# A change to a kernel

A Trainium2 kernel in raw Bass. Each change is traced through the code before it is run; then its result is given, and at the end why.

## The inputs

From the reference program:

~~~python
kernel_name = 'mk_hybrid_d2_jaxref_r4_5d9b63'
~~~

The reference program's inputs, by name, type and shape:

~~~text
L0_attn_a_x: float32 [8, 512, 256]
L0_attn_a_W_q: float32 [256, 256]
L0_attn_a_W_k: float32 [256, 256]
L0_attn_a_W_v: float32 [256, 256]
L0_attn_a_W_o: float32 [256, 256]
L0_attn_a_W_down_kv: float32 [256, 64]
L0_attn_a_W_up_k: float32 [64, 256]
L0_attn_a_W_up_v: float32 [64, 256]
L0_attn_b_Wqkv: float32 [256, 768]
L0_attn_b_Wo: float32 [256, 256]
L0_ffn_Wg: float32 [256, 256]
L0_ffn_bg: float32 [256]
L0_ffn_We: float32 [8, 256, 256]
L0_ffn_be: float32 [8, 256]
L1_attn_a_qkv_w: float32 [768, 256]
L1_attn_a_out_w: float32 [256, 256]
L1_attn_a_out_b: float32 [256]
L1_attn_b_w_dk: float32 [256, 128]
L1_attn_b_b_dk: float32 [128]
L1_attn_b_w_dv: float32 [256, 128]
L1_attn_b_b_dv: float32 [128]
L1_attn_b_w_uk: float32 [128, 256]
L1_attn_b_b_uk: float32 [256]
L1_attn_b_w_uv: float32 [128, 256]
L1_attn_b_b_uv: float32 [256]
L1_attn_b_w_o: float32 [256, 256]
L1_attn_b_b_o: float32 [256]
L1_ffn_Wr: float32 [256, 8]
L1_ffn_W1: float32 [8, 256, 1024]
L1_ffn_W2: float32 [8, 1024, 256]
~~~

## The kernel

This version passes the check below. Parts that the changes do not touch are left out, as marked.

~~~python
from contextlib import ExitStack
import numpy as np
import concourse.bass as bass
from concourse import mybir
F32, BF16 = mybir.dt.float32, mybir.dt.bfloat16
I32, U32 = mybir.dt.int32, mybir.dt.uint32
ALU, ACT, AX = mybir.AluOpType, mybir.ActivationFunctionType, mybir.AxisListType
P = 128
NB, S, D = 8, 512, 256
H, HD = 16, 16
E = 8
F = 1024
T = NB * S
NT = T // P
EPS = 1e-5
def apart(eng, value, held):
    if isinstance(value, int):
        return value
    value = eng.to_reg(value)
    eng.wait_ge(held, 16)
    return value
HALF_TILES = NT // 2
CAP = T // E
HALF_SLOTS = T // 2 + E * P
EXPERT_TILES = HALF_SLOTS // P
CAP_SLOTS = E * CAP
ROW_W, STATS, RSTD_COL, GATE, TOKEN, TOKEN_LAST = D + 8, slice(D, D + 2), D + 2, D + 4, D + 5, D + 6
NO_TOKEN = 1 << 20
# ... lines 29 to 41 stand in the diff
    RING, NQ = 8, NT // 4
    with ExitStack() as ctx:
        def sb(name, shape, dt):
            return ctx.enter_context(nc.sbuf_tensor(f"{g['layer']}_{name}", shape, dt))
        def sem(name):
            return nc.alloc_semaphore(f"{g['layer']}_{name}")
        psT = ctx.enter_context(nc.psum_tensor(f"{g['layer']}_turned", [P, 2, S], F32))
        psL = ctx.enter_context(nc.psum_tensor(f"{g['layer']}_logits_results", [P, 4, S], F32))
        psR = ctx.enter_context(nc.psum_tensor(f"{g['layer']}_ranks", [P, HALF_TILES, E], F32))
        psC = ctx.enter_context(nc.psum_tensor(f"{g['layer']}_totals", [P, HALF_TILES, E], F32))
        wg, bg = sb("wg", [P, 2, D], F32), sb("bg", [P, D], F32)
        we, be = sb("we", [P, 2, E * D], F32), sb("be", [P, E * D], F32)
        nmr = sb("nmr", [P, NT], F32)
        xnT, lg = sb("xnT", [P, 2, 2, S], F32), sb("lg", [P, 4, 2, D], F32)
        top, idx = sb("top", [P, 4, 8], F32), sb("idx", [P, 4, 8], U32)
        ntop, sums = sb("ntop", [P, NT], F32), sb("sums", [P, NT], F32)
        first, low3 = sb("first", [P, NT], U32), sb("low3", [P, HALF_TILES], U32)
        ex = sb("ex", [P, 2, D], F32)
        best, rank = sb("best", [P, HALF_TILES], F32), sb("rank", [P, HALF_TILES], F32)
        ohb = sb("ohb", [P, HALF_TILES, E], BF16)
        tot, inc = sb("tot", [P, E, HALF_TILES], F32), sb("inc", [P, E, HALF_TILES], F32)
        rk = sb("rk", [P, HALF_TILES, E], F32)
        cnt_i, blk, blk_inc = sb("cnt_i", [P, E], I32), sb("blk", [P, E], F32), sb("blk_inc", [P, E], F32)
        past, tef = sb("past", [P, EXPERT_TILES, E], F32), sb("tef", [P, EXPERT_TILES], F32)
        te = [sb(f"te{h}", [P, EXPERT_TILES], I32) for h in range(2)]
        xin, xT = sb("xin", [P, RING, D], F32), sb("xT", [P, 2, 2, P], F32)
        y, st = sb("y", [P, RING, D], F32), sb("st", [P, 4, 6], F32)
        gate_loaded, loaded = sem("gate_in"), sem("weights_in")
        root, rstd_done, xn_ready = sem("root"), sem("rstd_done"), sem("xn_ready")
        n_ready, n_taken = sem("normal_turned"), sem("normal_taken")
        l_ready, l_taken = sem("logits_ready"), sem("logits_taken")
# ... lines 73 to 79 stand in the diff
        block = ctx.enter_context(nc.Block())
        TILES = 2 * EXPERT_TILES
        def place(n):
            return n // EXPERT_TILES, slice(n % EXPERT_TILES * P, n % EXPERT_TILES * P + P)
        def tile_experts(engine, ring):
            half, at = divmod(ring * RING, EXPERT_TILES)
            _, values = nc.values_load_multi_w_load_instructions(te[half][0:1, at:at + RING], engines=[engine], min_val=0,
                                                                 max_val=(E - 1) * D)
            return values
        @block.gpsimd
        def _(pool):
            pool.dma_start(we[:, :, :], ins["we"]).then_inc(loaded, 16)
            pool.dma_start(be[:, :], ins["be"]).then_inc(loaded, 16)
            pool.wait_ge(g["cleared"], 16 * CLEARS)
            for h in range(2):
                pool.wait_ge(slots_ready, h + 1)
                dispatch(pool, g, XN, xe[h], range(HALF_TILES * h, HALF_TILES * h + HALF_TILES), scattered[h],
                         t_taken if h else None)
            for r in range(RING):
                pool.wait_ge(y_stored[r], 16 * (EXPERT_TILES // RING))
            for q in range(NB // 2):
                results.gather(pool, q, y_taken, EXPERT_TILES + 4 * q)
        @block.sync
        def _(sp):
            sp.dma_start(wg[:, :, :], ins["wg"]).then_inc(gate_loaded, 16)
            sp.dma_start(bg[:, :], ins["bg"]).then_inc(gate_loaded, 16)
# ... lines 106 to 112 stand in the diff
            def store(n):
                half, rows = place(n)
                sp.wait_ge(y_taken, n + 1)
                sp.dma_start(ye[half][rows, :], y[:, n % RING, :]).then_inc(y_stored[n % RING], 16)
            for n in range(RING):
                load(n)
            for n in range(TILES):
                store(n)
                if n + RING < TILES:
                    load(n + RING)
            for r in range(RING):
                sp.wait_ge(y_stored[r], 16 * (TILES // RING))
        @block.tensor
        def _(pe):
            def turn_normal(q):
                pe.wait_ge(xn_ready, 4 * q + 4)
                for c in range(2):
                    if q:
                        pe.wait_ge(n_taken, 2 * q + (c - 1))
                    for t in range(4):
                        last = pe.transpose(psT[:, c, t * P:(t + 1) * P], XN[:, 4 * q + t, c * P:(c + 1) * P], ident[:, :])
                    last.then_inc(n_ready, 1)
            def score(q):
                pe.wait_ge(n_taken, 2 * q + 2)
                for pair in range(2):
                    n = 2 * q + pair
                    if n >= 4:
                        pe.wait_ge(l_taken, n - 3)
                    for t in range(2):
                        tok = (2 * pair + t) * P
                        for c in range(2):
                            last = pe.matmul(psL[:, n % 4, t * D:(t + 1) * D], xnT[:, q % 2, c, tok:tok + P], wg[:, c, :],
                                             start=(c == 0), stop=(c == 1))
                    last.then_inc(l_ready, 1)
            def count(h):
                pe.wait_ge(oh_ready, h + 1)
                flat = ohb[:, :, :].rearrange("p t e -> p (t e)")
                pe.matmul(psR[:, :, :].rearrange("p t e -> p (t e)"), g["before"][:, :], flat, start=True,
                          stop=True).then_inc(counted, 1)
                pe.matmul(psC[:, :, :].rearrange("p t e -> p (t e)"), g["ones"][:, :], flat, start=True,
                          stop=True).then_inc(counted, 1)
            def turn(n):
                pe.wait_ge(x_loaded[n % RING], 16 * (n // RING + 1))
                if n >= 2:
                    pe.wait_ge(t_taken, n - 1)
                for c in range(2):
                    last = pe.transpose(psT[:, n % 2, c * P:(c + 1) * P], xin[:, n % RING, c * P:(c + 1) * P], ident[:, :])
                last.then_inc(t_ready, 1)
            def expert(n, at):
                pe.wait_ge(t_taken, n + 1)
                if n >= 2:
                    pe.wait_ge(y_taken, n - 1)
                for c in range(2):
                    last = pe.matmul(psL[:, n % 2, 0:D], xT[:, n % 2, c, :], we[:, c, bass.ds(at, D)], start=(c == 0),
                                     stop=(c == 1))
                last.then_inc(y_ready, 1)
            pe.wait_ge(gate_loaded, 32)
            turn_normal(0)
            for q in range(1, NQ):
                turn_normal(q)
                score(q - 1)
                if q == NQ // 2 + 1:
                    count(0)
            score(NQ - 1)
            pe.wait_ge(l_taken, 2 * NQ)
            count(1)
            pe.wait_ge(loaded, 32)
            turn(0)
            for ring in range(TILES // RING):
                pe.wait_ge(te_ready, ring * RING // EXPERT_TILES + 1)
                at = tile_experts(mybir.EngineType.PE, ring)
                for r in range(RING):
                    n = ring * RING + r
                    if n + 1 < TILES:
                        turn(n + 1)
                    expert(n, at[r])
        @block.scalar
        def _(act):
            act.activation(RSTD[:, 1, :], MV[:, :, 1], ACT.Sqrt, bias=g["eps"][:, :]).then_inc(root, 1)
            def normalise(q):
# ... lines 193 to 229 left out
        def _(dve):
# ... lines 231 to 235 left out
            def over_experts(ap):
                return ap.unsqueeze(2).to_broadcast([P, HALF_TILES, E])
            def over_tiles(ap):
                return ap.unsqueeze(1).to_broadcast([P, HALF_TILES, E])
            def top_logits(q):
                for pair in range(2):
                    n = 2 * q + pair
                    dve.wait_ge(l_ready, n + 1)
                    if n >= 4:
                        dve.wait_ge(exp_done, 2 * n - 6)
                    dve.tensor_tensor(lg[:, n % 4, :, :], psL[:, n % 4, :].rearrange("p (t d) -> p t d", t=2),
                                      bg[:, :].unsqueeze(1).to_broadcast([P, 2, D]), ALU.add).then_inc(l_taken, 1)
                    dve.wait_ge(l_taken, n + 1)
                    for t in range(2):
                        dve.max(top[:, 2 * pair + t, :], lg[:, n % 4, t, :]).then_inc(top_done, 1)
                    dve.wait_ge(top_done, 6 * n + 2)
                    for t in range(2):
                        k = 2 * pair + t
                        i = 4 * q + k
                        dve.max_index(idx[:, k, :], top[:, k, :], lg[:, n % 4, t, :]).then_inc(top_done, 1)
                        dve.tensor_scalar(ntop[:, i:i + 1], top[:, k, 0:1], -1.0, None, ALU.mult).then_inc(top_done, 1)
                dve.wait_ge(top_done, 12 * q + 12)
                dve.tensor_copy(first[:, 4 * q:4 * q + 4], idx[:, :, 0]).then_inc(first_done, 1)
            def slots(h):
                ts = slice(HALF_TILES * h, HALF_TILES * h + HALF_TILES)
                dve.wait_ge(first_done, (h + 1) * NQ // 2)
                link(dve.tensor_scalar(low3[:, :], first[:, ts], E - 1, None, ALU.bitwise_and))
                link(dve.tensor_copy(best[:, :], low3[:, :]))
                dve.tensor_tensor(ohb[:, :, :], over_tiles(con["up8"]), over_experts(best[:, :]), ALU.is_equal).then_inc(
                    oh_ready, 1)
                dve.wait_ge(counted, 2 * h + 2)
                link(dve.tensor_copy(tot[:, :, :], psC[:, :, :].rearrange("p t e -> p e t")))
                link(dve.tensor_tensor_scan(inc[:, :, :].rearrange("p e t -> p (e t)"), con["resets"],
                                            tot[:, :, :].rearrange("p e t -> p (e t)"), 0.0, ALU.mult, ALU.add))
                link(dve.tensor_scalar(cnt_i[:, :], inc[:, :, HALF_TILES - 1], float(P - 1), None, ALU.add))
                link(dve.tensor_scalar(cnt_i[:, :], cnt_i[:, :], P.bit_length() - 1, None, ALU.arith_shift_right))
                link(dve.tensor_copy(blk[:, :], cnt_i[:, :]))
                link(dve.tensor_tensor_scan(blk_inc[:, :], con["ones8"], blk[:, :], 0.0, ALU.mult, ALU.add))
                link(dve.tensor_tensor(blk[:, :], blk_inc[:, :], blk[:, :], ALU.subtract))
                link(dve.tensor_scalar(blk[:, :], blk[:, :], float(P), None, ALU.mult))
                link(dve.tensor_tensor(tot[:, :, :], inc[:, :, :], tot[:, :, :], ALU.subtract))
                link(dve.tensor_tensor(rk[:, :, :], psR[:, :, :], tot[:, :, :].rearrange("p e t -> p t e"), ALU.add))
                link(dve.tensor_tensor(rk[:, :, :], rk[:, :, :], over_tiles(blk[:, :]), ALU.add))
                link(dve.tensor_tensor(rk[:, :, :], rk[:, :, :], ohb[:, :, :], ALU.mult))
                link(dve.tensor_reduce(rank[:, :], rk[:, :, :], AX.X, ALU.add))
                dve.tensor_copy(slot[:, ts], rank[:, :]).then_inc(slots_ready, 1)
                link(dve.tensor_tensor(past[:, :, :], con["tiles"].unsqueeze(2).to_broadcast([P, EXPERT_TILES, E]),
                                       blk_inc[:, :].unsqueeze(1).to_broadcast([P, EXPERT_TILES, E]), ALU.is_ge))
                link(dve.tensor_reduce(tef[:, :], past[:, :, :], AX.X, ALU.add))
                link(dve.tensor_scalar(tef[:, :], tef[:, :], float(E - 1), float(D), ALU.min, ALU.mult))
                dve.tensor_copy(te[h][:, :], tef[:, :]).then_inc(te_ready, 1)
            def result(n, at):
                dve.wait_ge(y_ready, n + 1)
                if n >= RING:
                    dve.wait_ge(y_stored[n % RING], 16 * (n // RING))
                dve.tensor_tensor(y[:, n % RING, :], psL[:, n % 2, 0:D], be[:, bass.ds(at, D)], ALU.add).then_inc(y_taken, 1)
            dve.wait_ge(root, 1)
            dve.reciprocal(RSTD[:, 0, :], RSTD[:, 1, :]).then_inc(rstd_done, 1)
            dve.wait_ge(rstd_done, 1)
            dve.scalar_tensor_tensor(nmr[:, :], MV[:, :, 0], -1.0, RSTD[:, 0, :], ALU.mult, ALU.mult).then_inc(rstd_done, 1)
            dve.wait_ge(gate_loaded, 32)
            for h in range(2):
                for q in range(h * NQ // 2, (h + 1) * NQ // 2):
                    top_logits(q)
                slots(h)
            dve.wait_ge(exp_done, NT)
            link(dve.reciprocal(weight[:, :], sums[:, :]))
            dve.wait_ge(loaded, 32)
            for ring in range(TILES // RING):
                dve.wait_ge(te_ready, ring * RING // EXPERT_TILES + 1)
                at = tile_experts(mybir.EngineType.DVE, ring)
                for r in range(RING):
                    n = ring * RING + r
                    result(n, at[r])
                    if n >= TILES - RING and r % 2 == 1:
                        results.add(dve, r // 2, st)
class Results:
    capacity = False
    def __init__(self, nc, g):
        self.g, self.first_batch = g, NB // 2
        layer = g["layer"]
        self.gathered = [nc.alloc_semaphore(f"{layer}_gathered{q}") for q in range(NB)]
        self.scaled, self.added, self.stats, self.aggregated = (
            nc.alloc_semaphore(f"{layer}_{n}") for n in ("scaled", "added", "stats", "aggregated"))
    def gather(self, pool, q, paced_by=None, start=0):
        g = self.g
# ... lines 322 to 327 stand in the diff
    def scale(self, act, q):
        g = self.g
        act.wait_ge(self.gathered[q], 64)
        for i in range(4 * q, 4 * q + 4):
            act.activation(g["XN"][:, i, :], g["XN"][:, i, :], ACT.Relu, scale=g["weight"][:, i:i + 1]).then_inc(
                self.scaled, 1)
    def add(self, dve, q, st):
        g = self.g
        X, XN = g["X"], g["XN"]
        for t in range(4):
            i = 4 * q + t
            dve.wait_ge(self.scaled, 4 * q + t + 1)
            dve.tensor_tensor(X[:, i, :], X[:, i, :], XN[:, i, :], ALU.add).then_inc(self.added, 1)
        for t in range(4):
            dve.wait_ge(self.added, 4 * q + t + 1)
            dve.bn_stats(st[:, t, :], X[:, 4 * q + t, :]).then_inc(self.stats, 1)
        for t in range(4):
            dve.wait_ge(self.stats, 4 * q + t + 1)
            dve.bn_aggr(g["MV"][:, 4 * q + t, :], st[:, t, :]).then_inc(self.aggregated, 1)
class Rows:
    capacity, first_batch = True, 0
    def __init__(self, nc, g):
        self.g = g
        self.loaded = [nc.alloc_semaphore(f"{g['layer']}_rows_loaded{q}") for q in range(NB)]
    def load(self, sp, q):
        rows = self.g["next_rows"][4 * q * P:(4 * q + 4) * P, :].rearrange("(t p) d -> p t d", p=P)
        sp.dma_start(self.g["rows"][:, 4 * q:4 * q + 4, 0:D + 2], rows).then_inc(self.loaded[q], 16)
def routed_large(nc, g, ins, last_layer):
    X, XN, slot, rows = g["X"], g["XN"], g["slot"], g["rows"]
    token = TOKEN_LAST if last_layer else TOKEN
    to = ins["out"] if last_layer else g["next_rows"]
    WIDTH = D if last_layer else D + 2
    MV, RSTD, con = g["MV"], g["RSTD"], g["con"]
    GT = RANK_TILES
    FC = F // P
    QT = CAP // P
    with ExitStack() as ctx:
        def sb(name, shape, dt):
            return ctx.enter_context(nc.sbuf_tensor(f"{g['layer']}x_{name}", shape, dt))
        def sem(name):
            return nc.alloc_semaphore(f"{g['layer']}x_{name}")
        psT = ctx.enter_context(nc.psum_tensor(f"{g['layer']}x_turned", [P, 2, S], F32))
        psH = ctx.enter_context(nc.psum_tensor(f"{g['layer']}x_inner", [P, 2, S], F32))
        psY = ctx.enter_context(nc.psum_tensor(f"{g['layer']}x_logits_results", [P, 2, S], F32))
        psR = ctx.enter_context(nc.psum_tensor(f"{g['layer']}x_ranks", [P, GT, E], F32))
        psC = ctx.enter_context(nc.psum_tensor(f"{g['layer']}x_totals", [P, GT, E], F32))
        wg, xnT = sb("wg", [P, 2, E], F32), sb("xnT", [P, 2, 2, S], F32)
        lg, rk = sb("lg", [P, NT, E], F32), sb("rk", [P, GT, E], F32)
        over = sb("over", [P, GT, E], F32)
        ohb = sb("ohb", [P, GT, E], BF16)
        tot, inc = sb("tot", [P, E, GT + 1], F32), sb("inc", [P, E, GT + 1], F32)
        top, best, base, rank, keep, sums = (sb(n, [P, NT], F32) for n in ("top", "best", "base", "rank", "keep", "sums"))
        w1, w2 = sb("w1", [P, 2, 2, F], F32), sb("w2", [P, 2, FC, D], F32)
        xin, xT = sb("xin", [P, 2, QT, ROW_W], F32), sb("xT", [P, 2, 2, S], F32)
# ... lines 382 to 388 stand in the diff
        oh_ready, counted, steps = sem("one_hot_ready"), sem("counted"), sem("steps")
        shifted, exp_done, gated = sem("shifted"), sem("exp_done"), sem("gated")
        w_loaded = [sem(f"w_loaded{i}") for i in range(2)]
        x_loaded = [sem(f"x_loaded{i}") for i in range(2)]
        sent = [sem(f"sent{i}") for i in range(2)]
        kept, xnn_ready = sem("kept"), sem("tokens_normal")
        y_added, y_stats, y_done = sem("y_added"), sem("y_stats"), sem("y_done")
        t_ready, t_taken = sem("t_ready"), sem("t_taken")
        h_ready, y_ready = sem("h_ready"), sem("y_ready")
        h_even, h_odd = sem("h_even_taken"), sem("h_odd_taken")
        block = ctx.enter_context(nc.Block())
        @block.gpsimd
        def _(pool):
# ... lines 402 to 408 stand in the diff
                    pool.wait_ge(y_added if last_layer else y_done, e * QT + (t + 1))
                    pool.indirect_dma_start(
                        out=to, out_offset=bass.IndirectOffsetOnAxis(ap=xin[:, e % 2, t, token:token + 1].bitcast(I32), axis=0),
                        in_=y[:, e % 2, t, 0:WIDTH], in_offset=None, bounds_check=T - 1, oob_is_err=False).then_inc(
                            sent[e % 2], 16)
        @block.sync
        def _(sp):
            def weights(e, p):
                sp.dma_start(w1[:, p, :, :], ins["w1"][e]).then_inc(w_loaded[p], 16)
                sp.dma_start(w2[:, p, :, :], ins["w2"][e]).then_inc(w_loaded[p], 16)
            def tokens(e, p):
                sp.dma_start(xin[:, p, :, :], g["cap_xe"][e * CAP:(e + 1) * CAP, :].rearrange("(q p) d -> p q d", p=P)).then_inc(
                    x_loaded[p], 16)
            sp.dma_start(wg[:, :, :], ins["wg"]).then_inc(gate_loaded, 16)
            for p in range(2):
                weights(p, p)
# ... lines 425 to 431 stand in the diff
                sp.wait_ge(y_ready, (e - 2) * QT + QT)
                weights(e, e % 2)
                sp.wait_ge(sent[e % 2], 16 * QT * (e // 2))
                tokens(e, e % 2)
            sp.wait_ge(kept, 16 * NB)
            for p in range(2):
                sp.wait_ge(sent[p], 16 * QT * (E // 2))
        @block.tensor
        def _(pe):
            def turn_normal(q):
                pe.wait_ge(xn_ready, 4 * q + 4)
                for c in range(2):
                    if q:
                        pe.wait_ge(n_taken, 2 * q + (c - 1))
                    for t in range(4):
                        last = pe.transpose(psT[:, c, t * P:(t + 1) * P], XN[:, 4 * q + t, c * P:(c + 1) * P], g["ident"][:, :])
                    last.then_inc(n_ready, 1)
            def score(q):
                pe.wait_ge(n_taken, 2 * q + 2)
                if q >= 2:
                    pe.wait_ge(l_taken, q - 1)
                for t in range(4):
                    for c in range(2):
                        last = pe.matmul(psY[:, q % 2, t * E:(t + 1) * E], xnT[:, q % 2, c, t * P:(t + 1) * P], wg[:, c, :],
                                         start=(c == 0), stop=(c == 1))
                last.then_inc(l_ready, 1)
            def count(n):
                pe.wait_ge(oh_ready, n + 1)
                flat = ohb[:, :, :].rearrange("p t e -> p (t e)")
                pe.matmul(psR[:, :, :].rearrange("p t e -> p (t e)"), g["before"][:, :], flat, start=True,
                          stop=True).then_inc(counted, 1)
                pe.matmul(psC[:, :, :].rearrange("p t e -> p (t e)"), g["ones"][:, :], flat, start=True,
                          stop=True).then_inc(counted, 1)
            pe.wait_ge(gate_loaded, 16)
            turn_normal(0)
            turn_normal(1)
            score(0)
            turn_normal(2)
            score(1)
            score(2)
            count(0)
            for n in range(1, NT // GT):
                turn_normal(2 * n + 1)
                score(2 * n + 1)
                if 2 * n + 2 < NB:
                    turn_normal(2 * n + 2)
                    score(2 * n + 2)
                count(n)
            def turn(j, p):
                n = j * 2 + p
                pe.wait_ge(xnn_ready, n * QT + QT)
                for c in range(2):
                    if not (isinstance(n, int) and n == 0):
                        pe.wait_ge(t_taken, n * 2 + (c - 1))
                    for t in range(QT):
                        last = pe.transpose(psT[:, c, t * P:(t + 1) * P], xnn[:, p, t, c * P:(c + 1) * P], g["ident"][:, :])
                    last.then_inc(t_ready, 1)
            def inner(j, p):
                n = j * 2 + p
                pe.wait_ge(w_loaded[p], j * 32 + 32)
                pe.wait_ge(t_taken, n * 2 + 2)
                for f in range(FC):
                    if not (isinstance(n, int) and n == 0 and f < 2):
                        pe.wait_ge(h_even if f % 2 == 0 else h_odd, n * (FC // 2) + f // 2)
                    for c in range(2):
                        last = pe.matmul(psH[:, f % 2, :], w1[:, p, c, f * P:(f + 1) * P], xT[:, p, c, :],
                                         start=(c == 0), stop=(c == 1))
                    last.then_inc(h_ready, 1)
            def outer(j, p):
                n = j * 2 + p
                if n == 0:
                    pe.wait_ge(l_taken, NB)
                pe.wait_ge(h_even, n * (FC // 2) + FC // 2)
                pe.wait_ge(h_odd, n * (FC // 2) + FC // 2)
                for t in range(QT):
                    if not (isinstance(n, int) and n == 0 and t < 2):
                        pe.wait_ge(y_added, n * QT + (t - 1))
                    for f in range(FC):
                        last = pe.matmul(psY[:, t % 2, 0:D], hT[:, f, t * P:(t + 1) * P], w2[:, p, f, :],
                                         start=(f == 0), stop=(f == FC - 1))
# ... lines 512 to 526 left out
        def _(act):
# ... lines 528 to 539 left out
            exps(NT // GT - 1)
# ... lines 541 to 564 left out
        def _(dve):
# ... lines 566 to 572 left out
            def over_tiles(ap):
                return ap.unsqueeze(1).to_broadcast([P, GT, E])
# ... lines 575 to 582 left out
            def one_hot(n):
                ts = slice(GT * n, GT * n + GT)
                dve.wait_ge(l_taken, 2 * n + 2)
                link(dve.tensor_reduce(top[:, ts], lg[:, ts, :], AX.X, ALU.max))
                dve.tensor_tensor(over[:, :, :], lg[:, ts, :], over_experts(top[:, ts], GT), ALU.subtract).then_inc(shifted, 1)
                link(dve.tensor_tensor(rk[:, :, :], lg[:, ts, :], over_experts(top[:, ts], GT), ALU.is_ge))
                link(dve.tensor_tensor(rk[:, :, :], rk[:, :, :], over_tiles(con["down8"]), ALU.mult))
                link(dve.tensor_reduce(best[:, ts], rk[:, :, :], AX.X, ALU.max))
                dve.tensor_tensor(ohb[:, :, :], over_tiles(con["down8"]), over_experts(best[:, ts], GT), ALU.is_equal).then_inc(
                    oh_ready, 1)
                link(dve.tensor_scalar(base[:, ts], best[:, ts], -float(CAP), float(CAP * E), ALU.mult, ALU.add))
                if n:
                    link(dve.tensor_copy(tot[:, :, 0:1], inc[:, :, GT:GT + 1]))
            def slots(n):
                ts = slice(GT * n, GT * n + GT)
                dve.wait_ge(exp_done, n + 1)
                link(dve.tensor_reduce(sums[:, ts], over[:, :, :], AX.X, ALU.add))
                dve.reciprocal(rows[:, ts, GATE], sums[:, ts]).then_inc(gated, 1)
                dve.wait_ge(counted, 2 * n + 2)
                link(dve.tensor_copy(tot[:, :, 1:GT + 1], psC[:, :, :].rearrange("p t e -> p e t")))
# ... lines 603 to 605 left out
                link(dve.tensor_tensor(rk[:, :, :], psR[:, :, :], tot[:, :, 1:GT + 1].rearrange("p e t -> p t e"), ALU.add))
# ... lines 607 to 611 left out
                dve.tensor_tensor(slot[:, ts], rank[:, ts], keep[:, ts], ALU.add).then_inc(slots_ready, 1)
            if not last_layer:
                link(dve.tensor_copy(rows[:, :, TOKEN].bitcast(I32), g["ids"][:, 0:NT]))
                link(dve.tensor_copy(rows[:, :, TOKEN_LAST].bitcast(I32), g["ids"][:, NT:2 * NT]))
            else:
                link(dve.tensor_copy(rows[:, :, TOKEN_LAST].bitcast(I32), g["ids"][:, 0:NT]))
# ... lines 618 to 624 left out
            for n in range(NT // GT):
# ... lines 626 to 650 left out
            def outputs(j, p):
                n = j * 2 + p
                for t in range(QT):
                    dve.wait_ge(y_ready, n * QT + (t + 1))
                    if t == 0 and j:
                        dve.wait_ge(sent[p], j * (16 * QT))
# ... lines 657 to 668 left out
CON = [("up8", E), ("down8", E), ("ones8", E), ("resets", E * HALF_TILES), ("tiles", EXPERT_TILES),
       ("resets_carry", E * (RANK_TILES + 1))]
CON_WIDTH = sum(n for _, n in CON)
def global_tensors(nc, ctx):
    def sb(name, shape, dt):
        return ctx.enter_context(nc.sbuf_tensor(name, shape, dt))
    rows = sb("X", [P, NT, ROW_W], F32)
    g = {"rows": rows, "X": rows[:, :, 0:D], "MV": rows[:, :, STATS],
         "RSTD": rows[:, :, RSTD_COL:RSTD_COL + 2].rearrange("p t c -> p c t"), "ids": sb("ids", [P, 2 * NT], I32),
         "ident": sb("ident_sb", [P, P], F32), "identb": sb("identb", [P, P], BF16), "eps": sb("eps", [P, 1], F32),
         "before": sb("before", [P, P], BF16), "ones": sb("ones", [P, P], BF16),
         "con_sb": sb("con_sb", [P, CON_WIDTH], F32),
         "cleared": nc.alloc_semaphore("cleared"),
         "xe": [nc.dram_tensor(f"dispatched{h}", [HALF_SLOTS, D], F32, kind="Internal").ap() for h in range(2)],
         "ye": [nc.dram_tensor(f"results{h}", [HALF_SLOTS, D], F32, kind="Internal").ap() for h in range(2)],
         "cap_xe": nc.dram_tensor("cap_dispatched", [CAP_SLOTS, ROW_W], F32, kind="Internal").ap(),
         "next_rows": nc.dram_tensor("next_rows", [T, D + 2], F32, kind="Internal").ap()}
# ... lines 686 to 690 left out
def clears(g, zeros):
    def clear(xe):
        n, width = xe.shape[0] // P, xe.shape[1]
        return lambda eng: eng.dma_start(xe.rearrange("(a p) d -> p a d", p=P),
                                         zeros[:, 0:width].unsqueeze(1).to_broadcast([P, n, width])).then_inc(g["cleared"], 16)
    return [clear(g["xe"][0]), clear(g["xe"][1]), clear(g["cap_xe"])]
def routed_layer(nc, g, ins, capacity, last_layer=False, then=None):
    with ExitStack() as ctx:
        def sb(name, shape, dt):
            return ctx.enter_context(nc.sbuf_tensor(f"{g['layer']}_{name}", shape, dt))
        g = dict(g, XN=sb("XN", [P, NT, D], F32), slot=sb("slot", [P, NT], I32), weight=sb("weight", [P, NT], F32))
# ... lines 702 to 708 left out
def shape_constants():
    rows = {"up8": np.arange(E), "down8": E - np.arange(E), "ones8": np.ones(E),
            "resets": (np.arange(E * HALF_TILES) % HALF_TILES != 0),
            "tiles": np.arange(EXPERT_TILES),
            "resets_carry": (np.arange(E * (RANK_TILES + 1)) % (RANK_TILES + 1) != 0)}
    row = np.concatenate([rows[n] for n, _ in CON]).astype(np.float32)
# ... lines 715 to 718 left out
def prepare(nc, g, w, folded):
# ... lines 720 to 724 left out
    with ExitStack() as ctx:
        X, MV = g["X"], g["MV"]
        before = ctx.enter_context(nc.sbuf_tensor("before_f", [P, P], F32))
        st = ctx.enter_context(nc.sbuf_tensor("st", [P, NT, 6], F32))
# ... lines 729 to 736 left out
        def sem(name):
            return nc.alloc_semaphore(f"fold_{name}")
# ... lines 739 to 812 left out
        def _(pool):
            pool.memset(g["eps"][:, :], EPS)
            pool.memset(g["ones"][:, :], 1.0)
            pool.memset(g["rows"][:, :, GATE:ROW_W], 0.0)
        @block.vector
        def _(dve):
# ... lines 819 to 822 left out
            dve.wait_ge(bns_done, NT)
            for i in range(NT):
# ... lines 825 to 834 left out
            dve.tensor_copy(g["before"][:, :], before[:, :])
def mha_layer(nc, g, ins, decay, scale, project_q, biased, aside=(), results=None):
    X, MV, RSTD = g["X"], g["MV"], g["RSTD"]
# ... lines 838 to 841 left out
    FIRST = results.first_batch if results else NB
# ... lines 843 to 853 left out
    elif project_q:
# ... lines 855 to 878 left out
    XN = 4 if project_q else 8
# ... lines 880 to 889 left out
    RING = 3 if decay else 4
# ... lines 891 to 909 left out
    with ExitStack() as ctx:
        def sb(name, shape, dt):
            return ctx.enter_context(nc.sbuf_tensor(f"{g['layer']}_{name}", shape, dt))
        def sem(name):
            return nc.alloc_semaphore(f"{g['layer']}_{name}")
# ... lines 915 to 971 left out
        tiles = {"wq": wq, "wk": wk, "wv": wv, "wo": wo, "tab": tab}
        if decay:
            tiles["corr"] = corr
        if biased:
            tiles["kb"], tiles["xb"] = kb, xb
        def rows_of(nb, o, c, v):
            return scr[((nb * 2 + "kq".index(o)) * NV + v) * 2 + c]
        def wait_parts(eng, nb, j):
            n = nb * NCH + j
            if n >= RING:
                eng.wait_ge(scr_written[n % RING], 48 * (n // RING))
        def rotary_sums(eng, nb, j):
            if decay:
                return
            eng.wait_ge(rot_done, nb * 8 + (2 * j + 2))
            eng.tensor_tensor(sh[:, j % 2, :], sh[:, j % 2, :], tab[:, 1, :], ALU.mult).then_inc(sin_done, 1)
            eng.wait_ge(sin_done, nb * NCH + (j + 1))
            eng.tensor_tensor(fc[:, j % 2, :], fc[:, j % 2, :], sh[:, j % 2, :], ALU.add).then_inc(sum_done, 1)
        def first_part(eng, nb, j):
            if decay:
                eng.wait_ge(rot_done, nb * 8 + (j + 1))
            else:
                eng.wait_ge(sum_done, nb * NCH + (j + 1))
            wait_parts(eng, nb, j)
            eng.tensor_copy(parts[:, (nb * NCH + j) % RING, 0, :], fc[:, j % 2, :]).then_inc(p0_done, 1)
            eng.wait_ge(p0_done, nb * NCH + (j + 1))
            eng.tensor_tensor(rr[:, (nb * NCH + j) % RING, :], fc[:, j % 2, :], parts[:, (nb * NCH + j) % RING, 0, :], ALU.subtract).then_inc(r1_done, 1)
        def last_part(eng, nb, j):
            eng.wait_ge(p1_done, nb * NCH + (j + 1))
            eng.tensor_tensor(parts[:, (nb * NCH + j) % RING, 2, :], rr[:, (nb * NCH + j) % RING, :], parts[:, (nb * NCH + j) % RING, 1, :],
# ... lines 1002 to 1004 left out
        def _(sp):
            if late_rows:
                results.load(sp, 0)
            for name, src in ins["load"]:
                sp.dma_start(tiles[name][:], src).then_inc(loaded_by[name], 16)
# ... lines 1010 to 1017 left out
            def write_parts(nb, j):
# ... lines 1019 to 1021 left out
                rows = rows_of(nb, o, c, v).rearrange("(j d) (h t) -> (d h) j t", d=16, h=8)
                for first, i, n in ((0, 0, 3), (3, 1, 2), (5, 2, 1)):
# ... lines 1024 to 1027 left out
                    sp.dma_start(rows[:, first:first + n, :], src).then_inc(scr_written[slot], 16)
# ... lines 1029 to 1077 left out
        def _(pe):
            def work(tag, b, nb, name, halves=(0, 1)):
# ... lines 1080 to 1094 left out
                elif kind in "kq":
# ... lines 1096 to 1098 left out
                elif kind == "v":
# ... lines 1100 to 1104 left out
                elif kind == "mT":
# ... lines 1106 to 1110 left out
                elif kind == "OT":
# ... lines 1112 to 1114 left out
                elif kind == "aT":
                    for t in range(4):
                        last = pe.transpose(psM[:, m, t * P:(t + 1) * P], attn[:, t, n * P:(n + 1) * P], ident[:, :])
                elif kind == "Wo":
# ... lines 1119 to 1189 left out
            def body(tag, b):
                for s in range(64):
# ... lines 1192 to 1195 left out
                    if o % 4 == PV_AT:
                        if s > PV_AT:
                            value_sums(b, s // 4 - 1)
                        elif tag != "first":
                            value_sums(b - 1, 15)
                    for at, name in USES:
                        if name in ORDER[tag]:
# ... lines 1203 to 1205 left out
                            elif BEGIN.get(name) == s:
# ... lines 1207 to 1215 left out
        def _(act):
            def roots(tiles):
                act.activation(RSTD[:, 1, tiles], MV[:, tiles, 1], ACT.Sqrt, bias=g["eps"][:, :]).then_inc(root, 1)
            if late_rows:
                act.wait_ge(results.loaded[0], 16)
            roots(slice(0, READY) if results else slice(0, NT))
# ... lines 1222 to 1225 left out
            def take(tag, b, nb, name):
# ... lines 1227 to 1232 left out
                elif kind in "kq":
# ... lines 1234 to 1241 left out
                elif kind == "v":
# ... lines 1243 to 1246 left out
                elif kind == "mT":
# ... lines 1248 to 1275 left out
            if results:
                roots(slice(READY, NT))
# ... lines 1278 to 1283 left out
            def body(tag, b):
                for s in range(64):
# ... lines 1286 to 1295 left out
                    if o == PV_AT + 1:
                        if grp:
                            take_heads(b, grp - 1)
                        elif tag != "first":
# ... lines 1300 to 1316 left out
        def _(dve):
            def rstds(n, tiles):
                dve.wait_ge(root, n)
                dve.reciprocal(RSTD[:, 0, tiles], RSTD[:, 1, tiles]).then_inc(rstd_done, 1)
                dve.wait_ge(rstd_done, n)
            rstds(1, slice(0, READY) if results else slice(0, NT))
            def normalise(nb, t):
# ... lines 1324 to 1328 left out
                for c in range(2):
                    half = slice(c * P, (c + 1) * P)
                    dve.tensor_scalar(xn[:, t, half].rearrange("p (a y h) -> p h y a", a=8, y=2),
                                      X[:, i, half].rearrange("p (h y a) -> p h y a", y=2, a=8), MV[:, i, 0:1],
# ... lines 1333 to 1418 left out
            for j in range(NCH):
# ... lines 1420 to 1426 left out
                elif j % 2:
# ... lines 1428 to 1444 left out
            if results:
                rstds(2, slice(READY, NT))
# ... lines 1447 to 1521 left out
def single_head_layer(nc, g, ins, results):
# ... lines 1523 to 1525 left out
    with ExitStack() as ctx:
# ... lines 1527 to 1530 left out
        def sem(name):
            return nc.alloc_semaphore(f"{g['layer']}_{name}")
# ... lines 1533 to 1542 left out
        READY = 4 * results.first_batch
# ... lines 1544 to 1557 left out
        def _(pe):
            pe.wait_ge(loaded, 16 * len(LOADS))
            def work(b, p, i):
# ... lines 1561 to 1567 left out
                elif i < 4:
# ... lines 1569 to 1642 left out
        def _(act):
            def roots(tiles):
                act.activation(RSTD[:, 1, tiles], MV[:, tiles, 1], ACT.Sqrt, bias=g["eps"][:, :]).then_inc(root, 1)
            roots(slice(0, READY))
            def take(b, p, i):
# ... lines 1648 to 1653 left out
                elif i < 4:
# ... lines 1655 to 1700 left out
            results.scale(act, results.first_batch)
            body(0, 0)
            for q in range(results.first_batch + 1, NB):
# ... lines 1704 to 1706 left out
            roots(slice(READY, NT))
# ... lines 1708 to 1713 left out
        def _(dve):
            def rstds(n, tiles):
                dve.wait_ge(root, n)
                dve.reciprocal(RSTD[:, 0, tiles], RSTD[:, 1, tiles]).then_inc(rstd_done, 1)
# ... lines 1718 to 1771 left out
            for q in range(results.first_batch, NB - 2):
# ... lines 1773 to 1776 left out
            rstds(2, slice(READY, NT))
# ... lines 1778 to 1783 left out
        def _(pool):
            for q in range(results.first_batch, NB):
# ... lines 1786 to 1830 left out
def tables():
# ... lines 1832 to 1846 left out
    token = np.arange(T, dtype=np.int32).reshape(NT, P).T
    return {**t, "zeros": blank.view(np.float32), "ids": np.concatenate([token, np.full_like(token, NO_TOKEN)], 1)}
def layouts(L0_attn_a_x, L0_attn_a_W_q, L0_attn_a_W_k, L0_attn_a_W_v, L0_attn_a_W_o, L0_attn_a_W_down_kv,
# ... lines 1850 to 1853 left out
    tiles = L0_attn_a_x.reshape(NB, 4, P, D).transpose(0, 2, 1, 3)
    q, k, v = (L0_attn_b_Wqkv[:, i * D:(i + 1) * D] for i in range(3))
    cq, ck, cv = (L1_attn_a_qkv_w[i * D:(i + 1) * D] for i in range(3))
    return {
        "x": tiles,
# ... lines 1859 to 1888 left out
~~~

## The check

Each version is built for the chip and then run in the instruction-level simulator with its race detector on. The run must end, and the outputs must be finite and agree with the reference within bounds. A version can fail by a data race, a semaphore race, a deadlock, NaN or inf, wrong values, a read of memory that it has not written, or a refusal by the build. The simulator fills memory that was never written with NaN and refuses most reads of bytes that still belong to an earlier tile. The race detector takes semaphore waits and drains, with what follows from them, as order. Queue order serves between TensorE's matmuls and transposes, except in the row-tile case below; on another engine it does not order a compute instruction's write after an earlier compute instruction's read, whatever the distance. It also counts as data races, when nothing orders them, two engines on one PSUM bank and 32-partition quadrant, reads included; two matmuls from different row tiles of one tiling mode into one bank and quadrant; and two Pool instructions in which different Q7 cores both read or both write the same 16 partitions, the cores being counted from each operand's start partition. A wait on an engine's compute instruction covers its earlier compute instructions. Most reads of SBUF or PSUM bytes last written under another tensor's name are refused, padding included.

## Change 1, to the kernel above

~~~diff
--- before.py
+++ after.py
@@ -29,13 +29,20 @@
 BIG = 65536.0
 CLEARS = 3
 RANK_TILES = 8
-def dispatch(pool, g, rows, xe, tiles, scattered, paced_by=None):
+UNDER_WAY = 3
+def dispatch(pool, g, rows, xe, tiles, scattered, paced_by=None, sent=0):
     for n, i in enumerate(tiles):
+        place = (sent + n) % UNDER_WAY
         if paced_by:
             pool.wait_ge(paced_by, n + 1)
+        elif sent + n >= UNDER_WAY:
+            pool.wait_ge(scattered[place], 16 * ((sent + n) // UNDER_WAY))
         pool.indirect_dma_start(out=xe, out_offset=bass.IndirectOffsetOnAxis(ap=g["slot"][:, i:i + 1], axis=0),
                                 in_=rows[:, i, :], in_offset=None, bounds_check=xe.shape[0] - 1,
-                                oob_is_err=False).then_inc(scattered, 16)
+                                oob_is_err=False).then_inc(scattered[place], 16)
+def all_scattered(eng, scattered, tiles):
+    for place in range(UNDER_WAY):
+        eng.wait_ge(scattered[place], 16 * len(range(place, tiles, UNDER_WAY)))
 def routed_small(nc, g, ins, results):
     X, MV, RSTD, XN, slot, weight = (g[n] for n in ("X", "MV", "RSTD", "XN", "slot", "weight"))
     ident, con, xe, ye = g["ident"], g["con"], g["xe"], g["ye"]
@@ -73,7 +80,7 @@
         top_done, first_done, exp_done = sem("top_done"), sem("first_done"), sem("exp_done")
         steps, oh_ready, counted = sem("steps"), sem("one_hot_ready"), sem("counted")
         slots_ready, te_ready = sem("slots_ready"), sem("tile_experts_ready")
-        scattered = [sem(f"dispatched{h}") for h in range(2)]
+        scattered = [[sem(f"dispatched{h}_{i}") for i in range(UNDER_WAY)] for h in range(2)]
         x_loaded = [sem(f"x_loaded{i}") for i in range(RING)]
         y_stored = [sem(f"y_stored{i}") for i in range(RING)]
         t_ready, t_taken, y_ready, y_taken = sem("t_ready"), sem("t_taken"), sem("y_ready"), sem("y_taken")
@@ -106,7 +113,7 @@
             def load(n):
                 half, rows = place(n)
                 if n % EXPERT_TILES == 0:
-                    sp.wait_ge(scattered[half], 16 * HALF_TILES)
+                    all_scattered(sp, scattered[half], HALF_TILES)
                 if n >= RING:
                     sp.wait_ge(t_ready, n - RING + 1)
                 sp.dma_start(xin[:, n % RING, :], xe[half][rows, :]).then_inc(x_loaded[n % RING], 16)
@@ -322,6 +329,8 @@
         for n, i in enumerate(range(4 * q, 4 * q + 4)):
             if paced_by:
                 pool.wait_ge(paced_by, start + n + 1)
+            elif n == 1 and q > self.first_batch:
+                pool.wait_ge(self.gathered[q - 1], 64)
             pool.indirect_dma_start(out=g["XN"][:, i, :], out_offset=None, in_=g["ye"][q // (NB // 2)],
                                     in_offset=bass.IndirectOffsetOnAxis(ap=g["slot"][:, i:i + 1], axis=0)).then_inc(
                 self.gathered[q], 16)
@@ -382,7 +391,7 @@
         xnn = sb("xnn", [P, 2, QT, D], F32)
         hT = sb("hT", [P, FC, S], F32)
         y, st = sb("y", [P, 2, QT, D + 2], F32), sb("st", [P, QT, 6], F32)
-        scattered, slots_ready = sem("scattered"), sem("slots_ready")
+        scattered, slots_ready = [sem(f"scattered{i}") for i in range(UNDER_WAY)], sem("slots_ready")
         gate_loaded, root, rstd_done, xn_ready = sem("gate_loaded"), sem("root"), sem("rstd_done"), sem("xn_ready")
         n_ready, n_taken = sem("normal_turned"), sem("normal_taken")
         l_ready, l_taken = sem("logits_ready"), sem("logits_taken")
@@ -402,7 +411,7 @@
             pool.wait_ge(g["cleared"], 16 * CLEARS)
             for n in range(NT // GT):
                 pool.wait_ge(slots_ready, n + 1)
-                dispatch(pool, g, rows, g["cap_xe"], range(GT * n, GT * n + GT), scattered)
+                dispatch(pool, g, rows, g["cap_xe"], range(GT * n, GT * n + GT), scattered, sent=GT * n)
             pool.wait_ge(kept, 16 * NB)
             for e in range(E):
                 for t in range(QT):
@@ -425,7 +434,7 @@
             for q in range(NB):
                 keep_rows = to[4 * q * P:(4 * q + 4) * P, :].rearrange("(t p) d -> p t d", p=P)
                 sp.dma_start(keep_rows, rows[:, 4 * q:4 * q + 4, 0:WIDTH]).then_inc(kept, 16)
-            sp.wait_ge(scattered, 16 * NT)
+            all_scattered(sp, scattered, NT)
             for p in range(2):
                 tokens(p, p)
             for e in range(2, E):
~~~

### Trace

1. Hunks in order.
 - `dispatch` gains `UNDER_WAY = 3`, a `sent` argument, a `place` index and an `elif` wait. `scattered` is now indexed as a list. `all_scattered` is new.
 - `routed_small` allocates 2 x 3 semaphores, where it had 2.
 - `load` in `routed_small` waits through `all_scattered(sp, scattered[half], HALF_TILES)`.
 - `Results.gather` gains a wait on `gathered[q - 1]` at `n == 1` when it is not paced.
 - `routed_large` allocates 3 semaphores, where it had 1.
 - Its Pool body passes `sent=GT * n`.
 - Its SP body waits through `all_scattered(sp, scattered, NT)`.
 No tile, PSUM bank, shape or DMA operand changes.

2. Constants: T = 4096, NT = 32, HALF_TILES = 16, HALF_SLOTS = 2048 + 1024 = 3072, EXPERT_TILES = 24, GT = 8.

3. Small layer, half 0: `paced_by` is None and `sent` is 0.
 - n = 0, 1, 2: `sent + n >= UNDER_WAY` is false, so three DMAs go out on places 0, 1 and 2.
 - n = 3: place 0, wait for 16 * 1. One DMA was issued there (n = 0), so 16 is reached.
 - n = 8: place 2, wait for 32. Earlier DMAs there are n = 2 and 5, giving 32.
 - n = 15: place 0, wait for 80. Earlier are 0, 3, 6, 9 and 12, giving 80.
 Each wait asks for exactly what was issued before it on the same place. None depends on a later instruction.

4. Can partial increments of two DMAs meet one of these waits? The Trainium skill's DMA page warns that two in-flight DMAs sharing a semaphore can satisfy a lower count early. Here n = 6 on place 0 goes out only after its wait for 32, met by 0 and 3 in full. So at most one DMA is open per place in this branch, and the value waited for is always the whole issued sum. That rules out mixed increments.

5. Small layer, half 1: `t_taken if h else None` gives the paced branch, so no wait on `scattered` is made. Several DMAs can then be open on one place. Who waits on these semaphores? Only `all_scattered` in the printed code. It asks for `len(range(0, 16, 3))` = 6, `range(1, 16, 3)` = 5 and `range(2, 16, 3)` = 5, that is 96, 80 and 80. Places used by n = 0..15 are 0 six times (0, 3, 6, 9, 12, 15), 1 five times and 2 five times. The sum is 16 and each target is the final total, so no subset of increments can reach it.

6. Does SP's load still follow every scatter? `if n % EXPERT_TILES == 0` fires at n = 0 and n = 24, for halves 0 and 1. SP makes all three waits before the `dma_start` that reads `xe[half]`, and later loads follow on the same sequencer. Both inputs are covered: all 16 scatters of a half are complete.

7. Could half 1's pacing now lock up because half 0 is slower to issue? Inside `dispatch`, half 0 waits only on its own DMAs. SP loads half 0 after they land, PE turns those tiles, and `t_taken` rises.
 - Half 1's last scatter needs `t_taken` 16, and half 0 has 24 tiles, so loads of tiles 0..15 suffice.
 - Load 15 needs `t_ready` 8, and the stores before it need `y_taken` values from half 0.
 - DVE reaches `result` only after `slots(1)`, which does not wait on Pool.
 Nothing in that chain needs half 1's dispatch. It closes without a cycle.

8. Large layer: `sent` is 0, 8, 16, 24.
 - Group 1, n = 0: k = 8, place 2, wait for 16 * 2. Earlier are k = 2 and 5.
 - Group 2, n = 0: k = 16, place 1, wait for 80. Earlier are 1, 4, 7, 10 and 13, five DMAs.
 - Last, k = 31: place 1, wait for 160. Earlier are 1, 4, ..., 28, ten DMAs.
 The running index crosses groups without a reset. Had `sent` been left at 0, group 1 would have miscounted; `sent=GT * n` prevents that.

9. The final SP wait in the large layer: `range(0, 32, 3)` has 11, `range(1, 32, 3)` has 11 and `range(2, 32, 3)` has 10, total 32. Targets 176, 176 and 160 match the distribution of k = 0..31. `tokens(p, p)` reads `cap_xe` after that. The Pool scatter into `to` has its own `kept` wait, untouched.

10. `gather`: which calls take the new branch? The small layer's own call passes `y_taken`, q = 0..3, so it skips it. A following attention layer's Pool block, as printed for the single-head one, runs `for q in range(results.first_batch, NB)`, q = 4..7, though its body is left out.
 - q = 4: `q > self.first_batch` is false, no wait.
 - q = 5, n = 1: wait `gathered[4]` >= 64. Four gathers for q = 4 give 64 in all, issued earlier on Pool if the loop is in order.
 - q = 7, n = 1: wait `gathered[6]` >= 64, likewise.
 The target is the complete total. The wait only delays Pool, and a gather writes `XN` at the same tiles as before. `scale` still waits for `gathered[q]` 64. If the mha Pool block interleaves other work, this wait still depends only on earlier DMAs.

11. Do readers of `slot` or the source rows lose an order? In `routed_small` the half 0 gathers overwrite `XN` tiles 0..15 after `pool.wait_ge(y_stored[r], 48)`. Each such store follows SP's `all_scattered` for half 0. The overwrite is therefore still after the scatter read, through three semaphores instead of one.

12. Are old single-semaphore uses left? In printed code `scattered` appears only in the changed places. Lines 193 to 229 and most of 512 to 650 are left out; an unseen use of the list as a semaphore cannot be excluded, but none is shown.

13. Names: `place` inside `dispatch` is an integer local to that function, while `place(n)` in `routed_small` is a separate nested function. `load` calls the latter, so there is no shadowing. Semaphore names `dispatched0_0` and so on carry the layer prefix and differ from each other. The DRAM tensor names `dispatched0` and `dispatched1` do not match them.

14. Semaphore budget: the Trainium skill gives 256 per NeuronCore. A small layer's list goes from 39 to 43 (Results adds 12, unchanged), a large layer's from 33 to 35. The attention layers' lists and any release between layers are left out, so the total cannot be formed. The growth is small; it remains the main open risk.

15. Weighing: every count matches its issue pattern, every throttling wait depends on earlier DMAs only, and every consumer waits for full totals. The riskiest access is SP's read of `xe[half]` and `cap_xe` after the split, closed by `eng.wait_ge(scattered[place], 16 * len(range(place, tiles, UNDER_WAY)))`. The remaining doubt is a build refusal for semaphore count. A pass is the forecast.

Verdict before the run: it passes the check (chance of passing: 88 in 100).

### Result

The version passed the check.

## Why change 1 passed

A near version failed with a semaphore race:

~~~text
SemaphoreRace: Pool (I-10833) waits for semaphore $130 experts1_dispatched0 >= 16, which can be met by Pool (I-10824) (incremented it to 16) and also by Pool (I-10830) (incremented it to 48): on hardware the wait may pass after either.
~~~

From that version to this one (the hunks that bear on the fault; 3 others are left out):

~~~diff
--- before.py
+++ after.py
@@ -33,11 +33,15 @@
 def dispatch(pool, g, rows, xe, tiles, scattered, paced_by=None, sent=0):
     for n, i in enumerate(tiles):
+        place = (sent + n) % UNDER_WAY
         if paced_by:
             pool.wait_ge(paced_by, n + 1)
         elif sent + n >= UNDER_WAY:
-            pool.wait_ge(scattered, 16 * (sent + n - UNDER_WAY + 1))
+            pool.wait_ge(scattered[place], 16 * ((sent + n) // UNDER_WAY))
         pool.indirect_dma_start(out=xe, out_offset=bass.IndirectOffsetOnAxis(ap=g["slot"][:, i:i + 1], axis=0),
                                 in_=rows[:, i, :], in_offset=None, bounds_check=xe.shape[0] - 1,
-                                oob_is_err=False).then_inc(scattered, 16)
+                                oob_is_err=False).then_inc(scattered[place], 16)
+def all_scattered(eng, scattered, tiles):
+    for place in range(UNDER_WAY):
+        eng.wait_ge(scattered[place], 16 * len(range(place, tiles, UNDER_WAY)))
 def routed_small(nc, g, ins, results):
     X, MV, RSTD, XN, slot, weight = (g[n] for n in ("X", "MV", "RSTD", "XN", "slot", "weight"))
@@ -77,5 +81,5 @@
         steps, oh_ready, counted = sem("steps"), sem("one_hot_ready"), sem("counted")
         slots_ready, te_ready = sem("slots_ready"), sem("tile_experts_ready")
-        scattered = [sem(f"dispatched{h}") for h in range(2)]
+        scattered = [[sem(f"dispatched{h}_{i}") for i in range(UNDER_WAY)] for h in range(2)]
         x_loaded = [sem(f"x_loaded{i}") for i in range(RING)]
         y_stored = [sem(f"y_stored{i}") for i in range(RING)]
@@ -326,7 +330,6 @@
             if paced_by:
                 pool.wait_ge(paced_by, start + n + 1)
-            elif n >= UNDER_WAY or q > self.first_batch:
-                last = n - UNDER_WAY
-                pool.wait_ge(self.gathered[q if last >= 0 else q - 1], 16 * (last + 1 if last >= 0 else last + 5))
+            elif n == 1 and q > self.first_batch:
+                pool.wait_ge(self.gathered[q - 1], 64)
             pool.indirect_dma_start(out=g["XN"][:, i, :], out_offset=None, in_=g["ye"][q // (NB // 2)],
                                     in_offset=bass.IndirectOffsetOnAxis(ap=g["slot"][:, i:i + 1], axis=0)).then_inc(
~~~

The throttle in `dispatch` could most easily have broken. Pool has to know that an older scatter has landed while younger ones are in flight.

In the near version all scatters of a half raised one semaphore. Its wait was `pool.wait_ge(scattered, 16 * (sent + n - UNDER_WAY + 1))`. At n = 3 that asks for 16 with three scatters issued, total 48. The message says exactly this: `experts1_dispatched0 >= 16` can be met at 16 and also at 48.

The DMA skill page gives the rule. DMAs finish independently on up to 16 engines, so two in flight on one semaphore can fill a count that is meant for the first.

Here `place = (sent + n) % UNDER_WAY` gives each slot its own semaphore. The wait `16 * ((sent + n) // UNDER_WAY)` equals everything issued on that place, so only full landing meets it. At n = 3 it asks for 16, and only n = 0 has raised place 0.

The paced half has no throttle wait. `all_scattered` asks only for final totals of 96, 80 and 80.

The near `gather` waited on partial counts of `gathered[q]` too. The new one waits for 64, the total of `gathered[q - 1]`. That near gather wait is likely racy as well, but the message does not name it.

On a chip. No chip run of this version is shown, and a pass in the simulator leaves that open.

The trace in hindsight. Step 4 decided it: at most one scatter is open per place in the unpaced branch, and the wait names the whole issued sum. Steps 5, 9 and 10 carry the same test to the other waits.

Step 12 is false where it says "`scattered` appears only in the changed places". The small layer's Pool call passes `scattered[h]` on an unchanged line. It is harmless, because that element is now the inner list which `dispatch` indexes.

Step 10 rested in part on left-out Pool bodies, step 12 on left-out lines, and step 14 on a semaphore total that could not be formed. The pass settles these three for the check. The counts 39 to 43 and 33 to 35 in step 14 recount correctly.

To carry over. When DMA issue is throttled by waiting on older DMAs, check that each wait's value equals everything issued so far on that semaphore, or that every increment it does not count is ordered after the counted ones. A partial count with younger DMAs in flight on the same semaphore, not ordered after the counted ones, can be met by the wrong increments.
